# A change to a kernel

A Trainium2 kernel in Tile for eight cores. Each change is traced through the code before it is run; then its result is given, and at the end why.

## The inputs

From the reference program:

~~~python
kernel_name = 'mk_xattn_ffn_d1_seqx_r4_9c4b88'
~~~

The reference program's inputs, by name, type and shape, before any split over the cores:

~~~text
x: bfloat16 [2, 1024, 256]
ctx_1024: bfloat16 [2, 77, 256]
L0_xattn_q_w: bfloat16 [256, 256]
L0_xattn_q_b: bfloat16 [256]
L0_xattn_kv_w: bfloat16 [512, 256]
L0_xattn_kv_b: bfloat16 [512]
L0_xattn_qn_w: bfloat16 [16]
L0_xattn_qn_b: bfloat16 [16]
L0_xattn_kn_w: bfloat16 [16]
L0_xattn_kn_b: bfloat16 [16]
L0_xattn_out_w: bfloat16 [256, 256]
L0_xattn_out_b: bfloat16 [256]
L0_ffn_gate_w: bfloat16 [256, 8]
L0_ffn_w1: bfloat16 [8, 256, 1024]
L0_ffn_b1: bfloat16 [8, 1024]
L0_ffn_w2: bfloat16 [8, 1024, 256]
L0_ffn_b2: bfloat16 [8, 256]
~~~

## The kernel

This version passes the check below. Parts that the changes do not touch are left out, as marked.

~~~python
import numpy as np
import ml_dtypes
import concourse.bass as bass
import concourse.tile as tile
from concourse import mybir
from concourse.dve_ops import TENSOR_SCALAR_MUL_SAT as COPY
from concourse.libnrt import get_dma_mask_from_physical
from concourse.replica_groups import PhysicalAddress, logical_to_physical_core_id
BF = mybir.dt.bfloat16
F16 = mybir.dt.float16
F32 = mybir.dt.float32
U32 = mybir.dt.uint32
I32 = mybir.dt.int32
AF = mybir.ActivationFunctionType
ALU = mybir.AluOpType
AX = mybir.AxisListType
ENG = mybir.EngineType
H, HD, S2, D, F, E = 16, 16, 77, 256, 1024, 8
NF = F // 128
NS = 512
CAP = 256
WHY = "top-2 picks of 256 tokens: a count is in 1..256 after the clamp, an offset in 0..512"
def input_shard_spec():
    return {
        "x": ("core_a", ("core_b", "hbm"), None),
        "ctx_1024": ("core_a", None, None),
    }
def _consts():
    ident = np.eye(128, dtype=np.float32)
    g = np.arange(128) // HD
    cmat = ident - (g[:, None] == g[None, :]) / HD
    i = np.arange(128)
    utri = (i[:, None] < i[None, :]).astype(np.float32)
    mask = g[:, None] == np.arange(8)[None, :]
    early = np.concatenate([ident, cmat], 1).astype(ml_dtypes.bfloat16)
    late = np.concatenate([utri, mask], 1).astype(ml_dtypes.bfloat16)
    return early, late
def _rope():
    inv = 1.0 / 10000.0 ** (np.arange(0, HD, 2, dtype=np.float64) / HD)
    tab = np.zeros((8, 128, 2, 2, HD), np.float32)
    for r in range(8):
        pos = (r % 4) * 256 + 2 * np.arange(128)[:, None] + np.arange(2)[None]
        ang = (pos[..., None].astype(np.float32) * inv.astype(np.float32)).astype(np.float64)
        tab[r, :, 0, :, 0::2] = tab[r, :, 0, :, 1::2] = np.cos(ang) * 0.25
        tab[r, :, 1, :, 0::2] = -np.sin(ang) * 0.25
        tab[r, :, 1, :, 1::2] = np.sin(ang) * 0.25
    return tab.reshape(8 * 128, 4 * HD)
def kernel(tc, ins, outs):
# ... lines 49 to 56 left out
    with (
        tc.tile_pool(name="w", bufs=1) as W,
        tc.tile_pool(name="wk", bufs=2) as K,
        tc.tile_pool(name="ps", bufs=6, space=bass.MemoryType.PSUM) as P,
    ):
        x = W.tile([128, 2, D], BF, name="x")
        ctx = W.tile([S2, D], BF, name="ctx")
        kvw = W.tile([128, 4, D], BF, name="kvw")
        qw = W.tile([128, 2, D], BF, name="qw")
        ow = W.tile([128, 2, D], BF, name="ow")
        ce = W.tile([128, 256], BF, name="ce")
        cl = W.tile([128, 128 + 8], BF, name="cl")
        iota = W.tile([128, NS], F16, name="iota")
        rope = W.tile([128, 2, 2, HD], F32, name="rope")
        nrow = W.tile([1, 4, HD], BF, name="nrow")
        qb = W.tile([128, 2], BF, name="qb")
        kvb = W.tile([128, 2], BF, name="kvb")
        obc = W.tile([128, 2], BF, name="obc")
        vb = W.tile([1, D], BF, name="vb")
        ob = W.tile([1, D], BF, name="ob")
        gw = W.tile([128, 2, E], BF, name="gw")
        b1r = W.tile([128, 128], BF, name="b1r")
        b2 = W.tile([E, D], BF, name="b2")
        w1 = [W.tile([128, 2, F], BF, name=f"w1_{e}") for e in range(E)]
        w2 = [W.tile([128, NF, D], BF, name=f"w2_{e}") for e in range(E)]
# ... lines 82 to 109 left out
        ident, cmat = ce[:, 0:128], ce[:, 128:256]
        utri = cl[:, 0:128]
        kmask = W.tile([128, 8, S2], BF, name="kmask")
        R2 = range(2)
        def bank(shape, dt=F32, tag="p", bufs=None, name="pt"):
            return P.tile(shape, dt, tag=tag, name=name, **({"bufs": bufs} if bufs else {}))
        hv = lambda ap: ap.rearrange("p (h d) -> p h d", h=H)
        def rstd(dst, src, epscol, scale=1.0):
            nc.scalar.activation(out=dst, in_=src, func=AF.Ln, bias=epscol, scale=scale)
            nc.scalar.activation(out=dst, in_=dst, func=AF.Exp, scale=-0.5)
        def hilo(dst, src):
            nc.vector.tensor_copy(out=dst[..., 0, :], in_=src)
            nc.vector.tensor_tensor(out=dst[..., 1, :], in0=src, in1=dst[..., 0, :], op=ALU.subtract)
        ones = W.tile([128, 128], BF, name="ones")
        c256 = W.tile([128, 128], BF, name="c256")
        eps = W.tile([128, 2], F32, name="eps")
        kpad = W.tile([S2, H, 32], BF, name="kpad")
        vaug = W.tile([S2, H, 17], BF, name="vaug")
        qpad = [W.tile([128, H, 32], BF, name=f"qpad{t}") for t in R2]
        sel = W.tile([128, 2, E, CAP], BF, name="sel")
        yT = W.tile([128, 2, NS + CAP], BF, name="yT")
        landing = W.tile([128, 8, 2, D], BF, name="landing")
        iota8 = W.tile([128, E], U32, name="iota8")
        clamp = W.tile([1, 2, E], F32, name="clamp")
        xn = W.tile([128, 2, D], BF, name="xn")
        mv1 = W.tile([128, 2, 2], F32, name="mv1")
        rs1 = W.tile([128, 2], F32, name="rs1")
        qwT = W.tile([128, 2, D], BF, name="qwT")
        owT = W.tile([128, 2, D], BF, name="owT")
        kwT = W.tile([128, 2, D], BF, name="kwT")
        vwT = W.tile([128, 2, D], BF, name="vwT")
        ctxT = W.tile([128, 2, S2], BF, name="ctxT")
        xnT = [W.tile([128, 2, 128], BF, name=f"xnT{t}") for t in R2]
        xT = [W.tile([128, 2, 128], BF, name=f"xT{t}") for t in R2]
        nw = W.tile([128, 4, HD], BF, name="nw")
        qbr = W.tile([1, D], BF, name="qbr")
        kbr = W.tile([1, D], BF, name="kbr")
        def wT(src, dst, rhs, eng):
            ps = bank([128, 2, 2, 128])
            for ch in R2:
                for o in R2:
                    nc.tensor.matmul(ps[:, ch, o, :], lhsT=src[:, o, ch * 128 : ch * 128 + 128], rhs=rhs, start=True, stop=True)
            eng(out=dst[:], in_=ps[:].rearrange("p c o n -> p c (o n)"))
        def tr2(src, dst, eng):
            ps = bank([128, 2, 128], BF)
            for ch in R2:
                nc.tensor.transpose(ps[:, ch, :], src(ch), ident)
            eng(out=dst[:], in_=ps[:])
        junk = W.tile([128, 512], BF, name="junk")
        vcopy, acopy = nc.vector.tensor_copy, nc.scalar.copy
# ... lines 160 to 162 left out
        with tc.manual_schedule(engines={ENG.PE, ENG.DVE, ENG.Activation, ENG.Pool}):
# ... lines 164 to 173 left out
            nc.vector.memset(qpad[0][:], 0.0)
            nc.vector.memset(qpad[1][:], 0.0)
            acc = [bank([128, 512], tag="acc", bufs=2, name=f"acc{t}") for t in R2]
            accd = [acc[t][:, 0:D] for t in R2]
            def warm(n, to=acc[0], cols=512):
                for _ in range(n):
                    nc.tensor.matmul(to[:, 0:cols], lhsT=ones[:], rhs=junk[:, 0:cols], start=True, stop=True, skip_group_check=True)
            warm(7)
            for t in R2:
                st = K.tile([128, 6], F32, name="st")
                nc.vector.bn_stats(out=st[:], in_=x[:, t, :])
                nc.vector.bn_aggr(out=mv1[:, t, :], in_=st[:])
                rstd(rs1[:, t : t + 1], mv1[:, t, 1:2], eps[:, 0:1])
# ... lines 187 to 192 left out
            acopy(out=ctxT[:], in_=ps[:, :, 0:S2])
            def centred_row(b, dst):
                ps = bank([1, D])
                for o in R2:
                    nc.tensor.matmul(ps[:, o * 128 : o * 128 + 128], lhsT=b[:, o : o + 1], rhs=cmat, start=True, stop=True)
                acopy(out=dst[:], in_=ps[:])
# ... lines 199 to 202 left out
            for t in R2:
                q = bank([128, D])
                qps.append(q)
                for ch in R2:
                    nc.tensor.matmul(q[:], lhsT=xnT[t][:, ch, :], rhs=qwT[:, ch, :], start=ch == 0, stop=False)
                nc.tensor.matmul(q[:], lhsT=ones[0:1, :], rhs=qbr[:], start=False, stop=True)
            wT(kvw[:, 0:2], kwT, cmat, acopy)
            centred_row(kvb, kbr)
            kps = bank([S2, D])
            for ch in R2:
                nc.tensor.matmul(kps[:], lhsT=ctxT[:, ch, :], rhs=kwT[:, ch, :], start=ch == 0, stop=False)
            nc.tensor.matmul(kps[:], lhsT=ones[0:1, 0:S2], rhs=kbr[:], start=False, stop=True)
            nps = bank([128, 4, HD])
            nc.tensor.matmul(nps[:], lhsT=ones[0:1, :], rhs=nrow[:], start=True, stop=True)
            vcopy(out=nw[:], in_=nps[:])
            def square(src, n, name):
                sq = W.tile([n, D], F32, name=name)
                nc.scalar.activation(out=sq[:], in_=src, func=AF.Square)
                return sq
            def headsum(sq, n, name):
                ms = W.tile([n, H], F32, name=name)
                nc.vector.reduce_sum(out=ms[:], in_=sq[:].rearrange("p (h d) -> p h d", h=H), axis=AX.X)
                return ms
            def headrs(ms, n, name):
                rs = W.tile([n, H], F32, name=name)
                rstd(rs[:], ms[:], eps[0:n, 1:2], 1.0 / HD)
                return rs
            for t in R2:
                nc.tensor.matmul(accd[t], lhsT=ident, rhs=x[:, t, :], start=True, stop=False, skip_group_check=True)
            tabA = W.tile([128, 2, HD], BF, name="tabA")
            tabB = W.tile([128, 2, HD], BF, name="tabB")
            tabR = W.tile([128, 2, HD], BF, name="tabR")
            tmpR = W.tile([128, 2, HD], F32, name="tmpR")
            tmpS = W.tile([128, 2, HD], F32, name="tmpS")
            nsw = W.tile([128, 2, HD], BF, name="nsw")
# ... lines 238 to 247 left out
            kt = W.tile([S2, H, HD], BF, name="kt")
            kc = W.tile([S2, H, HD], BF, name="kc")
            hk = lambda ap: ap.unsqueeze(1).to_broadcast([S2, H, HD])
            hb = lambda ap: ap.unsqueeze(1).to_broadcast([128, H, HD])
            qc = [W.tile([128, H, HD], BF, name=f"qc{t}") for t in R2]
            qsb = [W.tile([128, H, HD], BF, name=f"qsb{t}") for t in R2]
            qsw = [W.tile([128, H, HD], BF, name=f"qsw{t}") for t in R2]
            t1 = [W.tile([128, H, HD], BF, name=f"t1{t}") for t in R2]
            t2 = [W.tile([128, H, HD], BF, name=f"t2{t}") for t in R2]
            qrs = [None, None]
            def q_in(t):
                q = qps[t]
                acopy(out=qsb[t][:], in_=hv(q[:]))
                q4 = q[:].rearrange("p (h i two) -> p h i two", h=H, two=2)
                s4 = qsw[t][:].rearrange("p h (i two) -> p h i two", two=2)
                for s in R2:
                    acopy(out=s4[:, :, :, s], in_=q4[:, :, :, 1 - s])
            def q_rope(t):
                nc.vector.tensor_tensor(out=t1[t][:], in0=qsb[t][:], in1=hb(tabA[:, t, :]), op=ALU.mult)
                nc.vector.tensor_tensor(out=t2[t][:], in0=qsw[t][:], in1=hb(tabB[:, t, :]), op=ALU.mult)
                nc.vector.tensor_add(out=t1[t][:], in0=t1[t][:], in1=t2[t][:])
            def q_out(t):
                nc.vector.tensor_tensor(out=t1[t][:], in0=t1[t][:], in1=qrs[t][:].unsqueeze(2).to_broadcast([128, H, HD]), op=ALU.mult)
                nc.vector.tensor_tensor(out=qc[t][:], in0=t1[t][:], in1=hb(tabR[:, t, :]), op=ALU.add)
                nc.gpsimd.tensor_copy(out=qpad[t][:, :, 0:HD], in_=qc[t][:])
            q0sq = square(qps[0][:], 128, "q0sq")
            q0m = headsum(q0sq, 128, "q0m")
            q1sq = square(qps[1][:], 128, "q1sq")
            q_in(0)
            ksq = square(kps[:], S2, "ksq")
            q1m = headsum(q1sq, 128, "q1m")
            km = headsum(ksq, S2, "km")
            qrs[0] = headrs(q0m, 128, "q0r")
            krs = headrs(km, S2, "kr")
            q_rope(0)
            nc.vector.tensor_tensor(out=kt[:], in0=hv(kps[:]), in1=krs[:].unsqueeze(2).to_broadcast([S2, H, HD]), op=ALU.mult)
            nc.vector.tensor_tensor(out=kt[:], in0=kt[:], in1=hk(nw[0:S2, 0, :]), op=ALU.mult)
            nc.vector.tensor_tensor(out=kc[:], in0=kt[:], in1=hk(nw[0:S2, 1, :]), op=ALU.add)
            nc.gpsimd.tensor_copy(out=kpad[:, :, 0:HD], in_=kc[:])
            q_in(1)
            kT = W.tile([128, 2, S2], BF, name="kT")
            kbd = [W.tile([128, 8, S2], BF, name=f"kbd{hh}") for hh in R2]
            kTp = W.tile([128, 4, S2], BF, name="kTp")
            ps = bank([128, 2, S2 + 1], BF)
            for hh in R2:
                nc.tensor.transpose(ps[:, hh, 0:S2], kc[:, 8 * hh : 8 * hh + 8, :], ident[0:S2, 0:S2])
            acopy(out=kT[:], in_=ps[:, :, 0:S2])
            tr2(lambda ch: x[:, 0, ch * 128 : ch * 128 + 128], xT[0], acopy)
            tr2(lambda ch: x[:, 1, ch * 128 : ch * 128 + 128], xT[1], acopy)
            qrs[1] = headrs(q1m, 128, "q1r")
            nc.gpsimd.tensor_tensor(out=kbd[1][:], in0=kmask[:], in1=kT[:, 1, :].unsqueeze(1).to_broadcast([128, 8, S2]), op=ALU.mult)
            q_out(0)
            nc.vector.tensor_tensor(out=kbd[0][:], in0=kmask[:], in1=kT[:, 0, :].unsqueeze(1).to_broadcast([128, 8, S2]), op=ALU.mult)
            qT = [W.tile([128, 2, 128], BF, name=f"qT{t}") for t in R2]
            tr2(lambda ch: qc[0][:, 8 * ch : 8 * ch + 8, :], qT[0], acopy)
            q_rope(1)
            q_out(1)
            ps = bank([128, 4, S2 + 1], BF)
            for hg in range(4):
                nc.tensor.transpose(ps[:, hg, 0:S2], kpad[:, 4 * hg : 4 * hg + 4, :], ident[0:S2, 0:S2])
            acopy(out=kTp[:], in_=ps[:, :, 0:S2])
            def maxima(t, hqs):
                for hq in hqs:
                    hh, h0 = hq // 2, (hq % 2) * 4
                    s1 = bank([128, 4, S2])
                    nc.tensor.matmul(s1[:], lhsT=qT[t][:, hh, :], rhs=kbd[hh][:, h0 : h0 + 4, :], start=True, stop=True)
                    nc.vector.reduce_max(out=qpad[t][:, 4 * hq : 4 * hq + 4, HD : HD + 1], in_=s1[:], axis=AX.X)
            qTp = [W.tile([128, 4, 128], BF, name=f"qTp{t}") for t in R2]
            pT = [W.tile([S2, 4, 4, 128], BF, name=f"pT{t}") for t in R2]
            def qpadT(t, eng):
                ps = bank([128, 4, 128], BF)
                for hg in range(4):
                    nc.tensor.transpose(ps[:, hg, :], qpad[t][:, 4 * hg : 4 * hg + 4, :], ident)
                eng(out=qTp[t][:], in_=ps[:])
            def scores(t, g):
                sT = bank([S2, 4, 128])
                for hg in range(4):
                    nc.tensor.matmul(sT[:, hg, :], lhsT=kTp[32 * g : 32 * g + 32, hg, :], rhs=qTp[t][32 * g : 32 * g + 32, hg, :], start=True, stop=True)
                nc.scalar.activation(out=pT[t][:, g], in_=sT[:], func=AF.Exp)
            oT = [W.tile([128, 2, 128], BF, name=f"oT{t}") for t in R2]
            on = [W.tile([128, H, HD], BF, name=f"on{t}") for t in R2]
            def values(t, o, g):
                for hg in range(4):
                    h = 4 * hg + g
                    nc.tensor.matmul(o[:, h, :], lhsT=pT[t][:, g, hg, :], rhs=vaug[:, h, :], start=True, stop=True)
            def normalise(t, o):
                ors = K.tile([128, H], F32, name="ors")
                nc.vector.reciprocal(out=ors[:], in_=o[:, :, 16])
                nc.vector.tensor_tensor(out=on[t][:], in0=o[:, :, 0:HD], in1=ors[:].unsqueeze(2).to_broadcast([128, H, HD]), op=ALU.mult)
            ghl = W.tile([128, 2, 2, E], BF, name="ghl")
            Ghl = W.tile([128, 2, 2, E], BF, name="Ghl")
            obg = W.tile([1, 2, E], BF, name="obg")
            gwc = W.tile([128, 2, E], F32, name="gwc")
            Gf = W.tile([128, 2, E], F32, name="Gf")
            obf = W.tile([1, E], F32, name="obf")
            maxima(0, range(4))
            tr2(lambda ch: qc[1][:, 8 * ch : 8 * ch + 8, :], qT[1], acopy)
            wT(kvw[:, 2:4], vwT, ident, acopy)
            maxima(1, range(2))
            qpadT(0, acopy)
            maxima(1, range(2, 4))
            scores(0, 0)
            scores(0, 1)
            vps = bank([S2, D])
            for ch in R2:
                nc.tensor.matmul(vps[:], lhsT=ctxT[:, ch, :], rhs=vwT[:, ch, :], start=ch == 0, stop=False)
            nc.tensor.matmul(vps[:], lhsT=ones[0:1, 0:S2], rhs=vb[:], start=False, stop=True)
            scores(0, 2)
            gmean = bank([128, E])
            for ch in R2:
                nc.tensor.matmul(gmean[:], lhsT=c256[:], rhs=gw[:, ch, :], start=ch == 0, stop=ch == 1)
            qpadT(1, vcopy)
            nc.vector.tensor_tensor(out=gwc[:], in0=gw[:], in1=gmean[:].unsqueeze(1).to_broadcast([128, 2, E]), op=ALU.subtract)
            vcopy(out=vaug[:, :, 0:HD], in_=hv(vps[:]))
            hilo(ghl, gwc[:])
            scores(0, 3)
            scores(1, 0)
            scores(1, 1)
            gps = bank([128, 3, E])
            for c in R2:
                for i in range(4):
                    nc.tensor.matmul(gps[:, c, :], lhsT=ow[:, i // 2, c * 128 : c * 128 + 128], rhs=ghl[:, i // 2, i % 2, :], start=i == 0, stop=i == 3)
            for i in range(4):
                nc.tensor.matmul(gps[0:1, 2, :], lhsT=obc[:, i // 2 : i // 2 + 1], rhs=ghl[:, i // 2, i % 2, :], start=i == 0, stop=i == 3)
            o0 = bank([128, H, 17])
            for g in range(4):
                values(0, o0, g)
            vcopy(out=Gf[:], in_=gps[:, 0:2, :])
            vcopy(out=obf[:], in_=gps[0:1, 2, :])
            normalise(0, o0)
            hilo(Ghl, Gf[:])
            hilo(obg, obf[:])
            scores(1, 2)
            wT(ow, owT, ident, vcopy)
            lg = bank([128, 2, E], name="lg")
            for t in R2:
                for i in range(4):
                    nc.tensor.matmul(lg[:, t, :], lhsT=xT[t][:, i // 2, :], rhs=ghl[:, i // 2, i % 2, :], start=t == 0 and i == 0, stop=False, skip_group_check=True)
            scores(1, 3)
            tr2(lambda ch: on[0][:, 8 * ch : 8 * ch + 8, :], oT[0], vcopy)
            for t in R2:
                for i in R2:
                    nc.tensor.matmul(lg[:, t, :], lhsT=ones[0:1, :], rhs=obg[:, i, :], start=False, stop=False, skip_group_check=True)
                nc.tensor.matmul(accd[t], lhsT=ones[0:1, :], rhs=ob[:], start=False, stop=False, skip_group_check=True)
            def project(t):
                for i in range(4):
                    nc.tensor.matmul(lg[:, t, :], lhsT=oT[t][:, i // 2, :], rhs=Ghl[:, i // 2, i % 2, :], start=False, stop=i == 3, skip_group_check=True)
                for ch in R2:
                    nc.tensor.matmul(accd[t], lhsT=oT[t][:, ch, :], rhs=owT[:, ch, :], start=False, stop=ch == 1, skip_group_check=True)
            project(0)
            cm = W.tile([128, 2, 2, 2, E], BF, name="cm")
            mm = W.tile([128, 2, E], BF, name="mm")
            top = W.tile([128, 2, 8], F32, name="top")
            tix = W.tile([128, 2, 8], U32, name="tix")
            dl = W.tile([128, 2], F32, name="dl")
            mv2 = W.tile([128, 2, 2], F32, name="mv2")
            rs2 = W.tile([128, 2], F32, name="rs2")
            xn2 = W.tile([128, 2, D], BF, name="xn2")
            g12 = W.tile([128, 2, 2], F32, name="g12")
            ge = W.tile([128, 2], F32, name="ge")
            slot = W.tile([128, 2, E], F32, name="slot")
            ints = W.tile([1, 2, E], I32, name="ints")
            i8 = iota8[:].unsqueeze(1).to_broadcast([128, 2, E])
            cnt = bank([1, 2, E])
            pos = bank([128, 3, E])
            def pick(e):
                for t in R2:
                    w = CAP if t else 128
                    nc.vector.tensor_scalar(out=sel[:, t, e, 0:w], in0=iota[:, 0:w], scalar1=slot[:, t, e : e + 1], scalar2=None, op0=ALU.is_equal)
            def choose(t):
                nc.vector.max(out=top[:, t, :], in_=lg[:, t, :])
                nc.vector.max_index(out=tix[:, t, :], in_max=top[:, t, :], in_values=lg[:, t, :])
                nc.vector.tensor_tensor(out=dl[:, t : t + 1], in0=top[:, t, 1:2], in1=top[:, t, 0:1], op=ALU.subtract)
                tb = tix[:, t, 0:2].unsqueeze(2).to_broadcast([128, 2, E])
                nc.vector.tensor_tensor(out=cm[:, t, :, 0, :], in0=i8, in1=tb, op=ALU.is_equal)
                nc.vector.tensor_tensor(out=cm[:, t, :, 1, :], in0=i8, in1=tb, op=ALU.is_gt)
                nc.vector.tensor_add(out=mm[:, t], in0=cm[:, t, 0, 0, :], in1=cm[:, t, 1, 0, :])
            def count(t):
                for i in R2:
                    nc.tensor.matmul(pos[:, t, :], lhsT=utri, rhs=cm[:, t, i, 0, :], start=t + i == 0, stop=False, skip_group_check=True)
                if t:
                    for i in R2:
                        nc.tensor.matmul(pos[:, 1, :], lhsT=ones[:], rhs=cm[:, 0, i, 0, :], start=False, stop=i == 1, skip_group_check=True)
                for i in R2:
                    nc.tensor.matmul(cnt[:], lhsT=ones[:, 0:1], rhs=cm[:, t, i], start=t + i == 0, stop=t + i == 2)
            def stats(t):
                st = K.tile([128, 6], F32, name="st")
                nc.vector.bn_stats(out=st[:], in_=accd[t])
                nc.vector.scalar_tensor_tensor(out=slot[:, t, :], in0=pos[:, t, :], scalar=1.0, in1=mm[:, t, :], op0=ALU.add, op1=ALU.mult)
                nc.vector.bn_aggr(out=mv2[:, t, :], in_=st[:])
                rstd(rs2[:, t : t + 1], mv2[:, t, 1:2], eps[:, 0:1])
                nc.scalar.activation(out=ge[:, t : t + 1], in_=dl[:, t : t + 1], func=AF.Exp, scale=rs2[:, t : t + 1])
            def apply(t):
                nc.vector.tensor_scalar(out=xn2[:, t, :], in0=accd[t], scalar1=mv2[:, t, 0:1], scalar2=rs2[:, t : t + 1], op0=ALU.subtract, op1=ALU.mult)
            o1 = bank([128, H, 17])
            for g in range(4):
                values(1, o1, g)
            choose(0)
            normalise(1, o1)
            tr2(lambda ch: on[1][:, 8 * ch : 8 * ch + 8, :], oT[1], acopy)
            count(0)
            stats(0)
            project(1)
            choose(1)
            count(1)
            apply(0)
            stats(1)
            nc.vector.tensor_tensor(out=ints[:], in0=cnt[:], in1=clamp[:], op=ALU.max)
            pick(0)
            apply(1)
            pick(1)
            nc.vector.tensor_scalar(out=g12[:, :, 1], in0=ge[:], scalar1=1.0, scalar2=None, op0=ALU.add)
            nc.vector.reciprocal(out=g12[:, :, 0], in_=g12[:, :, 1])
            nc.vector.tensor_tensor(out=g12[:, :, 1], in0=ge[:], in1=g12[:, :, 0], op=ALU.mult)
            dummy = W.tile([128, 1], F32, name="dummy")
            nc.scalar.activation(out=dummy[:], in_=ge[:, 1:2], func=AF.Gelu)
            def load(eng, ap, hi):
                _, vals = nc.values_load_multi_w_load_instructions(ap, engines=[eng], min_val=0, max_val=hi, skip_runtime_bounds_check_because=WHY)
                return vals
            iv = ints[:].rearrange("p a e -> p (a e)")
            pe_n = load(ENG.PE, iv[:, 0:E], CAP)
            act_n = load(ENG.Activation, iv[:, 0:E], CAP)
            dve_v = load(ENG.DVE, iv, NS)
            hT = [W.tile([128, NF, CAP], BF, name=f"hT{i}") for i in R2]
            xg = [W.tile([128, 2, CAP], BF, name=f"xg{i}") for i in range(3)]
            s_ev = tc.alloc_semaphore("s_ev")
            sg = W.tile([128, 2, NS], BF, name="sg")
            sgT = W.tile([128, 4, 2, 128], BF, name="sgT")
            cst = {eng: [getattr(nc, eng).to_reg(v) for v in vs] for eng, vs in (("tensor", (1,)), ("scalar", (1, CAP, 2)), ("vector", (1, CAP, 2, NS + CAP)))}
            def shapes(e):
                r1, r2 = nc.tensor.shape_register(2 * e), nc.tensor.shape_register(2 * e + 1)
                c1, = cst["tensor"]
                one = (c1, c1)
                nc.tensor.move_shape([r1, r2], [[(c1, pe_n[e]), one, one, one], [(0, pe_n[e]), one, one, one]])
                ra = nc.scalar.shape_register(e)
                c1, cap, c2 = cst["scalar"]
                one = (c1, c1)
                nc.scalar.move_shape([ra], [[(c1, act_n[e]), (cap, c2), one, one]])
                rv, ry = nc.vector.shape_register(2 * e), nc.vector.shape_register(2 * e + 1)
                c1, cap, c2, wide = cst["vector"]
                one = (c1, c1)
                nc.vector.move_shape([rv, ry], [[(c1, dve_v[e]), (cap, c2), one, one], [(c1, dve_v[e]), (wide, c2), one, one]])
                return r1, r2, ra, rv, ry
            def gather(e):
                r1, _, ra, rv, _ = rg[e]
                ps = bank([128, 2, CAP], name="ga")
                for ch in R2:
                    for t in R2:
                        nc.tensor.matmul(ps[:, ch, :].shape_from_register(r1), lhsT=xn2[:, t, ch * 128 : ch * 128 + 128], rhs=sel[:, t, e, :].shape_from_register(r1), start=t == 0, stop=t == 1)
                if e < 2:
                    vcopy(out=xg[e % 3][:].shape_from_register(rv), in_=ps[:].shape_from_register(rv))
                else:
                    nc.scalar.activation(out=xg[e % 3][:].shape_from_register(ra), in_=ps[:].shape_from_register(ra), func=AF.Copy)
            def up(e):
                r1, r2, ra, _, _ = rg[e]
                for b in range(4):
                    ps = bank([128, 2, CAP], name="up")
                    for j in R2:
                        f = 2 * b + j
                        for ch in R2:
                            nc.tensor.matmul(ps[:, j, :].shape_from_register(r1), lhsT=w1[e][:, ch, f * 128 : f * 128 + 128], rhs=xg[e % 3][:, ch, :].shape_from_register(r1), start=j + ch == 0, stop=False, skip_group_check=True)
                        nc.tensor.matmul(ps[:, j, :].shape_from_register(r1), lhsT=b1r[:], rhs=ident[:, e * NF + f : e * NF + f + 1].to_broadcast([128, CAP]).shape_from_register(r2), start=False, stop=True, skip_group_check=True)
                    nc.scalar.activation(out=hT[e % 2][:, 2 * b : 2 * b + 2, :].shape_from_register(ra), in_=ps[:].shape_from_register(ra), func=AF.Gelu)
            def down(e):
                r1, _, _, rv, ry = rg[e]
                ps = bank([128, 2, CAP], name="dn")
                for h in R2:
                    for f in range(NF):
                        nc.tensor.matmul(ps[:, h, :].shape_from_register(r1), lhsT=w2[e][:, f, h * 128 : h * 128 + 128], rhs=hT[e % 2][:, f, :].shape_from_register(r1), start=f == 0, stop=f == NF - 1)
                with tc.tile_critical(name=f"ev{e}", done={(s_ev, 1): [yT, ps]}):
                    nc.vector.custom_op(COPY, out=yT[:, :, bass.ds(dve_v[E + e], CAP)].shape_from_register(ry), in0=ps[:].shape_from_register(rv), s0=1.0, s1=1.0, imm2=3.38e38).then_inc(s_ev, 1)
            gateb = W.tile([128, 2, E], BF, name="gateb")
            gm = W.tile([128, 2, 2, E], F32, name="gm")
            psum = W.tile([128, 3, E], F32, name="psum")
            pall = W.tile([128, 2, E], F32, name="pall")
            pm = W.tile([128, 2, 2, E], F32, name="pm")
            place = W.tile([128, 2, 2], F32, name="place")
            gateT = W.tile([E, 2, 128], BF, name="gateT")
            def scatter_places():
                nc.gpsimd.tensor_tensor(out=gm[:], in0=cm[:, :, :, 0, :], in1=g12[:].unsqueeze(3).to_broadcast([128, 2, 2, E]), op=ALU.mult)
                nc.gpsimd.tensor_tensor(out=gateb[:], in0=gm[:, :, 0], in1=gm[:, :, 1], op=ALU.add)
                nc.gpsimd.tensor_tensor(out=pall[:], in0=psum[:, 0:2, :], in1=psum[:, 2, :].unsqueeze(1).to_broadcast([128, 2, E]), op=ALU.add)
                nc.gpsimd.tensor_tensor(out=pm[:], in0=cm[:, :, :, 0, :], in1=pall[:].unsqueeze(2).to_broadcast([128, 2, 2, E]), op=ALU.mult)
            oh = [[W.tile([128, NS], BF, name=f"oh{t}{i}") for i in R2] for t in R2]
            def scatter_rows(t):
                for i in R2:
                    nc.vector.tensor_scalar(out=oh[t][i][:], in0=iota[:], scalar1=place[:, t, i : i + 1], scalar2=g12[:, t, i : i + 1], op0=ALU.is_equal, op1=ALU.mult)
                nc.vector.tensor_add(out=sg[:, t, :], in0=oh[t][0][:], in1=oh[t][1][:])
            def scatter_matrix(t):
                ps = bank([128, 4, 128], BF)
                for k in range(4):
                    nc.tensor.transpose(ps[:, k, :], sg[:, t, k * 128 : k * 128 + 128], ident)
                vcopy(out=sgT[:, :, t, :], in_=ps[:])
            def gate_transposed():
                nc.vector.reduce_sum(out=place[:], in_=pm[:], axis=AX.X)
                ps = bank([E, 2, 128], BF)
                for t in R2:
                    nc.tensor.transpose(ps[:, t, :], gateb[:, t, :], ident)
                vcopy(out=gateT[:], in_=ps[:])
            def gate_bias():
                for t in R2:
                    nc.tensor.matmul(accd[t], lhsT=gateT[:, t, :], rhs=b2[:], start=False, stop=False, skip_group_check=True)
            def all_places():
                for u in range(4):
                    nc.tensor.matmul(pos[:, 2, :], lhsT=ones[:], rhs=cm[:, u // 2, u % 2, 1, :], start=False, stop=u == 3, skip_group_check=True)
                nc.vector.tensor_scalar(out=psum[:], in0=pos[:], scalar1=0.5, scalar2=None, op0=ALU.add)
            rg = {}
# ... lines 555 to 558 left out
            pick(2)
            extra = {
                0: [all_places], 1: [scatter_places], 2: [gate_transposed], 3: [lambda: scatter_rows(0)], 4: [gate_bias, lambda: scatter_rows(1)],
                5: [lambda: scatter_matrix(0)], 6: [lambda: scatter_matrix(1)],
            }
            for e in range(E + 1):
# ... lines 565 to 575 left out
        ys = W.tile([128, 4, D], BF, name="ys")
# ... lines 577 to 584 left out
        res = W.tile([128, 2, D], BF, name="res")
# ... lines 586 to 617 left out
~~~

## The check

Each version is built for the chip and then run in the instruction-level simulator with its race detector on. The run must end, and the outputs must be finite and agree with the reference within bounds. A version can fail by a data race, a semaphore race, a deadlock, NaN or inf, wrong values, a read of memory that it has not written, or a refusal by the build. The simulator fills memory that was never written with NaN and refuses most reads of bytes that still belong to an earlier tile. Tile gives a tile its slot at its first write; tiles of one tag take their slots in the order in which the code first writes them, while other ready work may be reordered; a deadlock over slots is found when the kernel is built. The race detector takes semaphore waits and drains, with what follows from them, as order. Queue order serves between TensorE's matmuls and transposes, except in the row-tile case below; on another engine it does not order a compute instruction's write after an earlier compute instruction's read, whatever the distance. It also counts as data races, when nothing orders them, two engines on one PSUM bank and 32-partition quadrant, reads included; two matmuls from different row tiles of one tiling mode into one bank and quadrant; and two Pool instructions in which different Q7 cores both read or both write the same 16 partitions, the cores being counted from each operand's start partition. A wait on an engine's compute instruction covers its earlier compute instructions. Most reads of SBUF or PSUM bytes last written under another tensor's name are refused, padding included.

## Change 1, to the kernel above

~~~diff
--- before.py
+++ after.py
@@ -175,10 +175,10 @@
             nc.vector.memset(qpad[1][:], 0.0)
             acc = [bank([128, 512], tag="acc", bufs=2, name=f"acc{t}") for t in R2]
             accd = [acc[t][:, 0:D] for t in R2]
-            def warm(n, to=acc[0], cols=512):
+            def warm(n, cols=256, start=False):
                 for _ in range(n):
-                    nc.tensor.matmul(to[:, 0:cols], lhsT=ones[:], rhs=junk[:, 0:cols], start=True, stop=True, skip_group_check=True)
-            warm(7)
+                    nc.tensor.matmul(acc[0][:, 512 - cols :], lhsT=ones[:], rhs=junk[:, 0:cols], start=start, stop=False, skip_group_check=True)
+            warm(7, 512, True)
             for t in R2:
                 st = K.tile([128, 6], F32, name="st")
                 nc.vector.bn_stats(out=st[:], in_=x[:, t, :])
@@ -206,27 +206,42 @@
                 for ch in R2:
                     nc.tensor.matmul(q[:], lhsT=xnT[t][:, ch, :], rhs=qwT[:, ch, :], start=ch == 0, stop=False)
                 nc.tensor.matmul(q[:], lhsT=ones[0:1, :], rhs=qbr[:], start=False, stop=True)
-            wT(kvw[:, 0:2], kwT, cmat, acopy)
+            sq = [W.tile([128, D], F32, name=f"q{t}sq") for t in R2]
+            ksq = W.tile([S2, D], F32, name="ksq")
+            qm = W.tile([128, 2, H], F32, name="qm")
+            qr = W.tile([128, 2, H], F32, name="qr")
+            km = W.tile([S2, H], F32, name="km")
+            kr = W.tile([S2, H], F32, name="kr")
+            qsb = [W.tile([128, H, HD], BF, name=f"qsb{t}") for t in R2]
+            qsw = [W.tile([128, H, HD], BF, name=f"qsw{t}") for t in R2]
+            def square(dst, src):
+                nc.scalar.activation(out=dst[:], in_=src, func=AF.Square)
+            def headsum(dst, src):
+                nc.vector.reduce_sum(out=dst, in_=src[:].rearrange("p (h d) -> p h d", h=H), axis=AX.X)
+            def swapped(t, s):
+                q4 = qps[t][:].rearrange("p (h i two) -> p h i two", h=H, two=2)
+                s4 = qsw[t][:].rearrange("p h (i two) -> p h i two", two=2)
+                acopy(out=s4[:, :, :, s], in_=q4[:, :, :, 1 - s])
+            square(sq[0], qps[0][:])
+            square(sq[1], qps[1][:])
+            headsum(qm[:, 0, :], sq[0])
+            wT(kvw[:, 0:2], kwT, cmat, vcopy)
             centred_row(kvb, kbr)
+            nps = bank([128, 4, HD])
+            nc.tensor.matmul(nps[:], lhsT=ones[0:1, :], rhs=nrow[:], start=True, stop=True)
+            vcopy(out=nw[:], in_=nps[:])
+            headsum(qm[:, 1, :], sq[1])
+            acopy(out=qsb[0][:], in_=hv(qps[0][:]))
+            swapped(0, 0)
+            swapped(0, 1)
             kps = bank([S2, D])
             for ch in R2:
                 nc.tensor.matmul(kps[:], lhsT=ctxT[:, ch, :], rhs=kwT[:, ch, :], start=ch == 0, stop=False)
             nc.tensor.matmul(kps[:], lhsT=ones[0:1, 0:S2], rhs=kbr[:], start=False, stop=True)
-            nps = bank([128, 4, HD])
-            nc.tensor.matmul(nps[:], lhsT=ones[0:1, :], rhs=nrow[:], start=True, stop=True)
-            vcopy(out=nw[:], in_=nps[:])
-            def square(src, n, name):
-                sq = W.tile([n, D], F32, name=name)
-                nc.scalar.activation(out=sq[:], in_=src, func=AF.Square)
-                return sq
-            def headsum(sq, n, name):
-                ms = W.tile([n, H], F32, name=name)
-                nc.vector.reduce_sum(out=ms[:], in_=sq[:].rearrange("p (h d) -> p h d", h=H), axis=AX.X)
-                return ms
-            def headrs(ms, n, name):
-                rs = W.tile([n, H], F32, name=name)
-                rstd(rs[:], ms[:], eps[0:n, 1:2], 1.0 / HD)
-                return rs
+            square(ksq, kps[:])
+            acopy(out=qsb[1][:], in_=hv(qps[1][:]))
+            nc.scalar.activation(out=qr[:], in_=qm[:], func=AF.Ln, bias=eps[:, 1:2], scale=1.0 / HD)
+            swapped(1, 0)
             for t in R2:
                 nc.tensor.matmul(accd[t], lhsT=ident, rhs=x[:, t, :], start=True, stop=False, skip_group_check=True)
             tabA = W.tile([128, 2, HD], BF, name="tabA")
@@ -250,41 +265,30 @@
             hk = lambda ap: ap.unsqueeze(1).to_broadcast([S2, H, HD])
             hb = lambda ap: ap.unsqueeze(1).to_broadcast([128, H, HD])
             qc = [W.tile([128, H, HD], BF, name=f"qc{t}") for t in R2]
-            qsb = [W.tile([128, H, HD], BF, name=f"qsb{t}") for t in R2]
-            qsw = [W.tile([128, H, HD], BF, name=f"qsw{t}") for t in R2]
             t1 = [W.tile([128, H, HD], BF, name=f"t1{t}") for t in R2]
             t2 = [W.tile([128, H, HD], BF, name=f"t2{t}") for t in R2]
-            qrs = [None, None]
-            def q_in(t):
-                q = qps[t]
-                acopy(out=qsb[t][:], in_=hv(q[:]))
-                q4 = q[:].rearrange("p (h i two) -> p h i two", h=H, two=2)
-                s4 = qsw[t][:].rearrange("p h (i two) -> p h i two", two=2)
-                for s in R2:
-                    acopy(out=s4[:, :, :, s], in_=q4[:, :, :, 1 - s])
-            def q_rope(t):
-                nc.vector.tensor_tensor(out=t1[t][:], in0=qsb[t][:], in1=hb(tabA[:, t, :]), op=ALU.mult)
-                nc.vector.tensor_tensor(out=t2[t][:], in0=qsw[t][:], in1=hb(tabB[:, t, :]), op=ALU.mult)
+            def q_mults(t, eng):
+                eng.tensor_tensor(out=t1[t][:], in0=qsb[t][:], in1=hb(tabA[:, t, :]), op=ALU.mult)
+                if t == 0:
+                    headsum(km[:], ksq)
+                eng.tensor_tensor(out=t2[t][:], in0=qsw[t][:], in1=hb(tabB[:, t, :]), op=ALU.mult)
+            def q_scaled(t):
                 nc.vector.tensor_add(out=t1[t][:], in0=t1[t][:], in1=t2[t][:])
+                nc.vector.tensor_tensor(out=t1[t][:], in0=t1[t][:], in1=qr[:, t, :].unsqueeze(2).to_broadcast([128, H, HD]), op=ALU.mult)
             def q_out(t):
-                nc.vector.tensor_tensor(out=t1[t][:], in0=t1[t][:], in1=qrs[t][:].unsqueeze(2).to_broadcast([128, H, HD]), op=ALU.mult)
                 nc.vector.tensor_tensor(out=qc[t][:], in0=t1[t][:], in1=hb(tabR[:, t, :]), op=ALU.add)
-                nc.gpsimd.tensor_copy(out=qpad[t][:, :, 0:HD], in_=qc[t][:])
-            q0sq = square(qps[0][:], 128, "q0sq")
-            q0m = headsum(q0sq, 128, "q0m")
-            q1sq = square(qps[1][:], 128, "q1sq")
-            q_in(0)
-            ksq = square(kps[:], S2, "ksq")
-            q1m = headsum(q1sq, 128, "q1m")
-            km = headsum(ksq, S2, "km")
-            qrs[0] = headrs(q0m, 128, "q0r")
-            krs = headrs(km, S2, "kr")
-            q_rope(0)
-            nc.vector.tensor_tensor(out=kt[:], in0=hv(kps[:]), in1=krs[:].unsqueeze(2).to_broadcast([S2, H, HD]), op=ALU.mult)
+            q_mults(0, nc.vector)
+            nc.scalar.activation(out=kr[:], in_=km[:], func=AF.Ln, bias=eps[0:S2, 1:2], scale=1.0 / HD)
+            nc.scalar.activation(out=qr[:], in_=qr[:], func=AF.Exp, scale=-0.5)
+            nc.scalar.activation(out=kr[:], in_=kr[:], func=AF.Exp, scale=-0.5)
+            swapped(1, 1)
+            q_mults(1, nc.gpsimd)
+            q_scaled(0)
+            nc.vector.tensor_tensor(out=kt[:], in0=hv(kps[:]), in1=kr[:].unsqueeze(2).to_broadcast([S2, H, HD]), op=ALU.mult)
             nc.vector.tensor_tensor(out=kt[:], in0=kt[:], in1=hk(nw[0:S2, 0, :]), op=ALU.mult)
             nc.vector.tensor_tensor(out=kc[:], in0=kt[:], in1=hk(nw[0:S2, 1, :]), op=ALU.add)
+            q_out(0)
             nc.gpsimd.tensor_copy(out=kpad[:, :, 0:HD], in_=kc[:])
-            q_in(1)
             kT = W.tile([128, 2, S2], BF, name="kT")
             kbd = [W.tile([128, 8, S2], BF, name=f"kbd{hh}") for hh in R2]
             kTp = W.tile([128, 4, S2], BF, name="kTp")
@@ -292,16 +296,14 @@
             for hh in R2:
                 nc.tensor.transpose(ps[:, hh, 0:S2], kc[:, 8 * hh : 8 * hh + 8, :], ident[0:S2, 0:S2])
             acopy(out=kT[:], in_=ps[:, :, 0:S2])
-            tr2(lambda ch: x[:, 0, ch * 128 : ch * 128 + 128], xT[0], acopy)
-            tr2(lambda ch: x[:, 1, ch * 128 : ch * 128 + 128], xT[1], acopy)
-            qrs[1] = headrs(q1m, 128, "q1r")
             nc.gpsimd.tensor_tensor(out=kbd[1][:], in0=kmask[:], in1=kT[:, 1, :].unsqueeze(1).to_broadcast([128, 8, S2]), op=ALU.mult)
-            q_out(0)
             nc.vector.tensor_tensor(out=kbd[0][:], in0=kmask[:], in1=kT[:, 0, :].unsqueeze(1).to_broadcast([128, 8, S2]), op=ALU.mult)
             qT = [W.tile([128, 2, 128], BF, name=f"qT{t}") for t in R2]
             tr2(lambda ch: qc[0][:, 8 * ch : 8 * ch + 8, :], qT[0], acopy)
-            q_rope(1)
+            q_scaled(1)
             q_out(1)
+            for t in R2:
+                nc.gpsimd.tensor_copy(out=qpad[t][:, :, 0:HD], in_=qc[t][:])
             ps = bank([128, 4, S2 + 1], BF)
             for hg in range(4):
                 nc.tensor.transpose(ps[:, hg, 0:S2], kpad[:, 4 * hg : 4 * hg + 4, :], ident[0:S2, 0:S2])
@@ -342,26 +344,28 @@
             obf = W.tile([1, E], F32, name="obf")
             maxima(0, range(4))
             tr2(lambda ch: qc[1][:, 8 * ch : 8 * ch + 8, :], qT[1], acopy)
-            wT(kvw[:, 2:4], vwT, ident, acopy)
+            tr2(lambda ch: x[:, 0, ch * 128 : ch * 128 + 128], xT[0], acopy)
             maxima(1, range(2))
             qpadT(0, acopy)
             maxima(1, range(2, 4))
             scores(0, 0)
+            wT(kvw[:, 2:4], vwT, ident, vcopy)
             scores(0, 1)
+            qpadT(1, vcopy)
+            scores(0, 2)
             vps = bank([S2, D])
             for ch in R2:
                 nc.tensor.matmul(vps[:], lhsT=ctxT[:, ch, :], rhs=vwT[:, ch, :], start=ch == 0, stop=False)
             nc.tensor.matmul(vps[:], lhsT=ones[0:1, 0:S2], rhs=vb[:], start=False, stop=True)
-            scores(0, 2)
+            vcopy(out=vaug[:, :, 0:HD], in_=hv(vps[:]))
+            scores(0, 3)
             gmean = bank([128, E])
             for ch in R2:
                 nc.tensor.matmul(gmean[:], lhsT=c256[:], rhs=gw[:, ch, :], start=ch == 0, stop=ch == 1)
-            qpadT(1, vcopy)
             nc.vector.tensor_tensor(out=gwc[:], in0=gw[:], in1=gmean[:].unsqueeze(1).to_broadcast([128, 2, E]), op=ALU.subtract)
-            vcopy(out=vaug[:, :, 0:HD], in_=hv(vps[:]))
             hilo(ghl, gwc[:])
-            scores(0, 3)
             scores(1, 0)
+            wT(ow, owT, ident, vcopy)
             scores(1, 1)
             gps = bank([128, 3, E])
             for c in R2:
@@ -369,31 +373,31 @@
                     nc.tensor.matmul(gps[:, c, :], lhsT=ow[:, i // 2, c * 128 : c * 128 + 128], rhs=ghl[:, i // 2, i % 2, :], start=i == 0, stop=i == 3)
             for i in range(4):
                 nc.tensor.matmul(gps[0:1, 2, :], lhsT=obc[:, i // 2 : i // 2 + 1], rhs=ghl[:, i // 2, i % 2, :], start=i == 0, stop=i == 3)
+            vcopy(out=Gf[:], in_=gps[:, 0:2, :])
+            vcopy(out=obf[:], in_=gps[0:1, 2, :])
+            hilo(Ghl, Gf[:])
+            hilo(obg, obf[:])
             o0 = bank([128, H, 17])
             for g in range(4):
                 values(0, o0, g)
-            vcopy(out=Gf[:], in_=gps[:, 0:2, :])
-            vcopy(out=obf[:], in_=gps[0:1, 2, :])
             normalise(0, o0)
-            hilo(Ghl, Gf[:])
-            hilo(obg, obf[:])
             scores(1, 2)
-            wT(ow, owT, ident, vcopy)
+            tr2(lambda ch: x[:, 1, ch * 128 : ch * 128 + 128], xT[1], vcopy)
+            scores(1, 3)
             lg = bank([128, 2, E], name="lg")
             for t in R2:
                 for i in range(4):
                     nc.tensor.matmul(lg[:, t, :], lhsT=xT[t][:, i // 2, :], rhs=ghl[:, i // 2, i % 2, :], start=t == 0 and i == 0, stop=False, skip_group_check=True)
-            scores(1, 3)
             tr2(lambda ch: on[0][:, 8 * ch : 8 * ch + 8, :], oT[0], vcopy)
             for t in R2:
                 for i in R2:
                     nc.tensor.matmul(lg[:, t, :], lhsT=ones[0:1, :], rhs=obg[:, i, :], start=False, stop=False, skip_group_check=True)
                 nc.tensor.matmul(accd[t], lhsT=ones[0:1, :], rhs=ob[:], start=False, stop=False, skip_group_check=True)
             def project(t):
+                for ch in R2:
+                    nc.tensor.matmul(accd[t], lhsT=oT[t][:, ch, :], rhs=owT[:, ch, :], start=False, stop=ch == 1, skip_group_check=True)
                 for i in range(4):
                     nc.tensor.matmul(lg[:, t, :], lhsT=oT[t][:, i // 2, :], rhs=Ghl[:, i // 2, i % 2, :], start=False, stop=i == 3, skip_group_check=True)
-                for ch in R2:
-                    nc.tensor.matmul(accd[t], lhsT=oT[t][:, ch, :], rhs=owT[:, ch, :], start=False, stop=ch == 1, skip_group_check=True)
             project(0)
             cm = W.tile([128, 2, 2, 2, E], BF, name="cm")
             mm = W.tile([128, 2, E], BF, name="mm")
@@ -405,6 +409,8 @@
             xn2 = W.tile([128, 2, D], BF, name="xn2")
             g12 = W.tile([128, 2, 2], F32, name="g12")
             ge = W.tile([128, 2], F32, name="ge")
+            nm = W.tile([128, 2], F32, name="nm")
+            cst = {eng: [getattr(nc, eng).to_reg(v) for v in vs] for eng, vs in (("tensor", (1,)), ("scalar", (1, CAP, 2)), ("vector", (1, CAP, 2, NS + CAP)))}
             slot = W.tile([128, 2, E], F32, name="slot")
             ints = W.tile([1, 2, E], I32, name="ints")
             i8 = iota8[:].unsqueeze(1).to_broadcast([128, 2, E])
@@ -414,10 +420,10 @@
                 for t in R2:
                     w = CAP if t else 128
                     nc.vector.tensor_scalar(out=sel[:, t, e, 0:w], in0=iota[:, 0:w], scalar1=slot[:, t, e : e + 1], scalar2=None, op0=ALU.is_equal)
-            def choose(t):
+            def choose(t, mid=lambda: None):
                 nc.vector.max(out=top[:, t, :], in_=lg[:, t, :])
+                mid()
                 nc.vector.max_index(out=tix[:, t, :], in_max=top[:, t, :], in_values=lg[:, t, :])
-                nc.vector.tensor_tensor(out=dl[:, t : t + 1], in0=top[:, t, 1:2], in1=top[:, t, 0:1], op=ALU.subtract)
                 tb = tix[:, t, 0:2].unsqueeze(2).to_broadcast([128, 2, E])
                 nc.vector.tensor_tensor(out=cm[:, t, :, 0, :], in0=i8, in1=tb, op=ALU.is_equal)
                 nc.vector.tensor_tensor(out=cm[:, t, :, 1, :], in0=i8, in1=tb, op=ALU.is_gt)
@@ -430,50 +436,47 @@
                         nc.tensor.matmul(pos[:, 1, :], lhsT=ones[:], rhs=cm[:, 0, i, 0, :], start=False, stop=i == 1, skip_group_check=True)
                 for i in R2:
                     nc.tensor.matmul(cnt[:], lhsT=ones[:, 0:1], rhs=cm[:, t, i], start=t + i == 0, stop=t + i == 2)
+            def slots(t):
+                nc.vector.scalar_tensor_tensor(out=slot[:, t, :], in0=pos[:, t, :], scalar=1.0, in1=mm[:, t, :], op0=ALU.add, op1=ALU.mult)
+            st2 = [W.tile([128, 6], F32, name=f"st2{t}") for t in R2]
             def stats(t):
-                st = K.tile([128, 6], F32, name="st")
-                nc.vector.bn_stats(out=st[:], in_=accd[t])
-                nc.vector.scalar_tensor_tensor(out=slot[:, t, :], in0=pos[:, t, :], scalar=1.0, in1=mm[:, t, :], op0=ALU.add, op1=ALU.mult)
-                nc.vector.bn_aggr(out=mv2[:, t, :], in_=st[:])
+                nc.vector.bn_aggr(out=mv2[:, t, :], in_=st2[t][:])
                 rstd(rs2[:, t : t + 1], mv2[:, t, 1:2], eps[:, 0:1])
-                nc.scalar.activation(out=ge[:, t : t + 1], in_=dl[:, t : t + 1], func=AF.Exp, scale=rs2[:, t : t + 1])
             def apply(t):
-                nc.vector.tensor_scalar(out=xn2[:, t, :], in0=accd[t], scalar1=mv2[:, t, 0:1], scalar2=rs2[:, t : t + 1], op0=ALU.subtract, op1=ALU.mult)
+                nc.vector.scalar_tensor_tensor(out=nm[:, t : t + 1], in0=mv2[:, t, 0:1], scalar=-1.0, in1=rs2[:, t : t + 1], op0=ALU.mult, op1=ALU.mult)
+                nc.scalar.activation(out=xn2[:, t, :], in_=accd[t], func=AF.Identity, scale=rs2[:, t : t + 1], bias=nm[:, t : t + 1])
             o1 = bank([128, H, 17])
             for g in range(4):
                 values(1, o1, g)
-            choose(0)
+            nc.vector.bn_stats(out=st2[0][:], in_=accd[0])
+            choose(0, lambda: stats(0))
+            apply(0)
             normalise(1, o1)
-            tr2(lambda ch: on[1][:, 8 * ch : 8 * ch + 8, :], oT[1], acopy)
+            tr2(lambda ch: on[1][:, 8 * ch : 8 * ch + 8, :], oT[1], vcopy)
             count(0)
-            stats(0)
+            slots(0)
             project(1)
-            choose(1)
+            nc.vector.bn_stats(out=st2[1][:], in_=accd[1])
+            choose(1, lambda: stats(1))
             count(1)
-            apply(0)
-            stats(1)
+            apply(1)
+            nc.scalar.preload_act_table_set("gelu_and_others")
             nc.vector.tensor_tensor(out=ints[:], in0=cnt[:], in1=clamp[:], op=ALU.max)
+            slots(1)
             pick(0)
-            apply(1)
-            pick(1)
-            nc.vector.tensor_scalar(out=g12[:, :, 1], in0=ge[:], scalar1=1.0, scalar2=None, op0=ALU.add)
-            nc.vector.reciprocal(out=g12[:, :, 0], in_=g12[:, :, 1])
-            nc.vector.tensor_tensor(out=g12[:, :, 1], in0=ge[:], in1=g12[:, :, 0], op=ALU.mult)
-            dummy = W.tile([128, 1], F32, name="dummy")
-            nc.scalar.activation(out=dummy[:], in_=ge[:, 1:2], func=AF.Gelu)
             def load(eng, ap, hi):
                 _, vals = nc.values_load_multi_w_load_instructions(ap, engines=[eng], min_val=0, max_val=hi, skip_runtime_bounds_check_because=WHY)
                 return vals
             iv = ints[:].rearrange("p a e -> p (a e)")
             pe_n = load(ENG.PE, iv[:, 0:E], CAP)
+            dve_n = load(ENG.DVE, iv[:, 0:E], CAP)
             act_n = load(ENG.Activation, iv[:, 0:E], CAP)
-            dve_v = load(ENG.DVE, iv, NS)
+            pick(1)
             hT = [W.tile([128, NF, CAP], BF, name=f"hT{i}") for i in R2]
             xg = [W.tile([128, 2, CAP], BF, name=f"xg{i}") for i in range(3)]
             s_ev = tc.alloc_semaphore("s_ev")
             sg = W.tile([128, 2, NS], BF, name="sg")
             sgT = W.tile([128, 4, 2, 128], BF, name="sgT")
-            cst = {eng: [getattr(nc, eng).to_reg(v) for v in vs] for eng, vs in (("tensor", (1,)), ("scalar", (1, CAP, 2)), ("vector", (1, CAP, 2, NS + CAP)))}
             def shapes(e):
                 r1, r2 = nc.tensor.shape_register(2 * e), nc.tensor.shape_register(2 * e + 1)
                 c1, = cst["tensor"]
@@ -486,7 +489,7 @@
                 rv, ry = nc.vector.shape_register(2 * e), nc.vector.shape_register(2 * e + 1)
                 c1, cap, c2, wide = cst["vector"]
                 one = (c1, c1)
-                nc.vector.move_shape([rv, ry], [[(c1, dve_v[e]), (cap, c2), one, one], [(c1, dve_v[e]), (wide, c2), one, one]])
+                nc.vector.move_shape([rv, ry], [[(c1, dve_n[e]), (cap, c2), one, one], [(c1, dve_n[e]), (wide, c2), one, one]])
                 return r1, r2, ra, rv, ry
             def gather(e):
                 r1, _, ra, rv, _ = rg[e]
@@ -515,7 +518,7 @@
                     for f in range(NF):
                         nc.tensor.matmul(ps[:, h, :].shape_from_register(r1), lhsT=w2[e][:, f, h * 128 : h * 128 + 128], rhs=hT[e % 2][:, f, :].shape_from_register(r1), start=f == 0, stop=f == NF - 1)
                 with tc.tile_critical(name=f"ev{e}", done={(s_ev, 1): [yT, ps]}):
-                    nc.vector.custom_op(COPY, out=yT[:, :, bass.ds(dve_v[E + e], CAP)].shape_from_register(ry), in0=ps[:].shape_from_register(rv), s0=1.0, s1=1.0, imm2=3.38e38).then_inc(s_ev, 1)
+                    nc.vector.custom_op(COPY, out=yT[:, :, bass.ds(dve_o[e], CAP)].shape_from_register(ry), in0=ps[:].shape_from_register(rv), s0=1.0, s1=1.0, imm2=3.38e38).then_inc(s_ev, 1)
             gateb = W.tile([128, 2, E], BF, name="gateb")
             gm = W.tile([128, 2, 2, E], F32, name="gm")
             psum = W.tile([128, 3, E], F32, name="psum")
@@ -547,6 +550,12 @@
             def gate_bias():
                 for t in R2:
                     nc.tensor.matmul(accd[t], lhsT=gateT[:, t, :], rhs=b2[:], start=False, stop=False, skip_group_check=True)
+            def gate_values():
+                nc.vector.tensor_tensor(out=dl[:], in0=top[:, :, 1], in1=top[:, :, 0], op=ALU.subtract)
+                nc.vector.tensor_tensor(out=ge[:], in0=dl[:], in1=rs2[:], op=ALU.mult)
+                nc.scalar.activation(out=ge[:], in_=ge[:], func=AF.Tanh, scale=0.5)
+                for i in R2:
+                    nc.gpsimd.tensor_scalar(out=g12[:, :, i], in0=ge[:], scalar1=0.5 if i else -0.5, scalar2=0.5, op0=ALU.mult, op1=ALU.add)
             def all_places():
                 for u in range(4):
                     nc.tensor.matmul(pos[:, 2, :], lhsT=ones[:], rhs=cm[:, u // 2, u % 2, 1, :], start=False, stop=u == 3, skip_group_check=True)
@@ -556,9 +565,10 @@
             gather(0)
             rg[1] = shapes(1)
             gather(1)
+            dve_o = load(ENG.DVE, iv[:, E:], NS)
             pick(2)
             extra = {
-                0: [all_places], 1: [scatter_places], 2: [gate_transposed], 3: [lambda: scatter_rows(0)], 4: [gate_bias, lambda: scatter_rows(1)],
+                0: [all_places, gate_values], 1: [scatter_places], 2: [gate_transposed], 3: [lambda: scatter_rows(0)], 4: [gate_bias, lambda: scatter_rows(1)],
                 5: [lambda: scatter_matrix(0)], 6: [lambda: scatter_matrix(1)],
             }
             for e in range(E + 1):
~~~

### Trace

1. Hunks in diff order.
 - `warm`: new signature, no `to`; writes `acc[0][:, 512 - cols :]`, `start` an argument, `stop=False`. Bank of `acc[0]`.
 - Q/K block: `square`, `headsum` rewritten, `swapped` taken out of `q_in`; new tiles `qm`, `qr`; `kwT` copy moves to DVE; `nps` goes before `kps`. Tag "p".
 - Rope block: `q_mults`, `q_scaled`, `q_out`; t=1 products go to Pool.
 - `xT[0]`, `xT[1]` transposes move later; `qpad` copies on Pool move later.
 - Middle: `wT` of `vwT` and `owT`, `vps`, `gps`, `o0` reordered; `project` swaps its two loops.
 - Router: `nm`, `st2`, `slots`; `apply` moves to ACT; `cst` moves up; a table preload is added.
 - Register loads split into `dve_n` and `dve_o`.
 - Gates: exp/reciprocal becomes Tanh in `gate_values`, run in `extra[0]`.

2. `warm`. `warm(7, 512, True)` writes columns 0..511 seven times, each with `start=True`, so every element is set. Does a later default call damage `accd[0]`? It writes `acc[0][:, 256:]` with `start=False`, while `accd[0]` is columns 0..255. It adds or overwrites in its own columns only, and clears no bits. The Trainium skill's PSUM page says that a first matmul clears the bank's bits; the residual's `start=True` therefore clears both halves, and a later warm write merely overwrites columns 256 up. Nothing printed reads those columns. Any other calls of `warm` in lines left out are not judged.

3. Q/K statistics. `headsum(qm[:, 0, :], sq[0])` and `headsum(qm[:, 1, :], sq[1])` fill all of `qm` [128, 2, 16]. `activation(out=qr[:], in_=qm[:], func=AF.Ln, bias=eps[:, 1:2]...)` comes after both in the code. `ksq` is written by `square(ksq, kps[:])`; `headsum(km[:], ksq)` sits inside `q_mults(0, nc.vector)`, before the `kr` Ln. Both Exp steps with -0.5 precede the readers `q_scaled(0)` and the first `kt` product. The scale 1/HD and the eps column match the old `headrs`. No read precedes its writer.

4. Swapped copies. `swapped(0,0)`, `swapped(0,1)` precede `q_mults(0, ...)`. `swapped(1,0)` comes after the `qr` Ln, and `swapped(1,1)` just before `q_mults(1, nc.gpsimd)`. Both halves of each `qsw` exist before use, and `qsb[1]` is copied earlier. For t=1 only the engine changes: operands `qsb`, `qsw`, `tabA`, `tabB`, `t1`, `t2` are SBUF tiles, so Pool's lack of a PSUM port does not matter.

5. Is there a Pool core race? `t1[1]` and `t2[1]` are different outputs, every operand starts at partition 0, so core k keeps partitions 16k..16k+15 throughout. `kpad` and `kc` have 77 partitions, also from 0. The DVE add in `q_scaled(1)` takes its inputs from Pool; Tile supplies that wait from the tile access. Closed.

6. Does the arithmetic of rope hold? t1 = q·A + swapped q·B, times `qr[:, t, :]` broadcast, plus `tabR`: the same four operations as before, the scaling merely moved from `q_out` into `q_scaled`. `qc[0]` is complete before its transpose. The Pool copies into `qpad` come after `q_out(1)`, before `qpadT(0)`, and `maxima` writes only column HD.

7. PSUM slots, tag "p", six. From `q0`: q0, q1, `kwT` bank, centred row, `nps`, `kps`. At `kps`'s first write only q1 is surely held; q0's last read, `swapped(0,1)`, is earlier. Even in strict rotation the seventh tile (`kT`'s bank) takes q0's slot and the eighth q1's, whose last read is `swapped(1,1)`, earlier again. `kps` is freed by the first `kt` product, before the twelfth tile. The middle section's banks are each evacuated by a following copy, reduction, activation or, for `gmean` and `o0`, DVE arithmetic.

8. Late section: `lg`, the `oT[0]` bank, `o1`, the `oT[1]` bank, `pos`, `cnt`, that order unchanged from before. `lg` is read last in `choose(1)`, before `gather(0)`. `cnt` is read by `ints`. `pos` lives until `all_places`, also as before the change. No added tile holds a slot across these. So the manual order on each queue likely gives no cycle either.

9. Middle reorder. `vwT` before `vps`, and `vaug` before `values(0, ...)`. `ghl` is written before `gps`. `owT` is written after `scores(1, 0)`, long before `project(0)`. `Ghl` and `obg` precede their matmuls. `xT[1]` is written just before the `lg` loop. Could an early `lg` start clear a partial sum? Only t=0, i=0 has `start`; columns for t=1 then overwrite on their first write. In `project`, `accd` and `lg` are different banks, so the swap changes no sum.

10. Router. `bn_stats(st2[0], accd[0])` follows `project(0)`. In `choose(0, ...)` the inserted `bn_aggr` falls between `max` and `max_index`; is match state lost? `max_index` receives `in_max=top[:, t, :]` as a tile, so no flop is carried over from `max`. `top` and `lg[:, 0]` are intact until `max_index`; `project(1)` writes `lg` later and Tile serialises that bank.

11. `apply`: nm = (mean·-1)·rs2, then Identity(accd·rs2 + nm) = (accd - mean)·rs2. The Trainium skill's ScalarE page gives `func(scale * in + bias)` with [128,1] pointer operands, and ScalarE may read PSUM. `xn2` is an SBUF bf16 tile. DVE `bn_stats` and the ACT read share a bank, but the ACT read needs `rs2` and `nm`, which derive from `bn_stats`, so they cannot coincide. `gate_bias` later writes the bank after both.

12. `slots(0)` reads `pos[:, 0, :]` after `count(0)`; `slots(1)` after `count(1)`; `mm` is written in each `choose`. `pick(0)` at slot columns for e=0 needs both t and follows `slots(1)`. Good.

13. Register loads. `ints` = max(cnt, clamp) is written before all loads. `iv[:, 0:E]` gives counts, `iv[:, E:]` offsets; `dve_o[e]` is the old `dve_v[E + e]`. `dve_o` is a closure name in `down`: is it bound before use? It is assigned after `gather(1)`, before the `for e in range(E + 1)` loop; the printed calls before it are gathers and shapes only. The total of DVE values stays 16. The lines of the loop are left out.

14. Gates. Old: ge = exp(d·rs2), weights 1/(1+ge) and ge/(1+ge). New: th = tanh(d·rs2/2); i=0 gives 0.5 - 0.5·th, i=1 gives 0.5 + 0.5·th. These are the same sigmoids. `dl` is [128,2] from `top[:, :, 1]` and `top[:, :, 0]`. `g12` is written by Pool in `extra[0]` and first read in `scatter_places`, `extra[1]`, same cores. Could the preload leave Tanh on a wrong table? The Trainium skill says the back end puts a load before every activation that needs one; `gelu_and_others` is a set it lists. Whether the builder method refuses anything is not shown by the printed lines.

15. Weighing. No printed line reads before its write, holds a slot past its need, or shifts a sum. The riskiest new access, if a line left out makes it, is `warm`'s unstarted write into the bank of `accd[0]`; it closes on `acc[0][:, 512 - cols :]`, disjoint from columns 0..255 at the default width. Residual doubt rests on omitted callers and the preload method. The forecast is that the version passes.

Verdict before the run: it passes the check (chance of passing: 86 in 100).

### Result

The version passed the check.

## Why change 1 passed

A near version read memory that it had not written, or went out of bounds:

~~~text
concourse.bass_interp.WorkerFailure: Worker process crashed during simulation: 1 (exit code 1), 2 (exit code 1), 3 (exit code 1), 4 (exit code 1), 5 (exit code 1), 6 (exit code 1), 7 (exit code 1), 8 (exit code 1)
Worker 1 raised RuntimeError: Attempt to read data for sbuf tensor km_282 (id: 76) accessed memory that's uninitialized
(The other workers' errors are in this exception's `raised`, and on stderr.)
~~~

From that version to this one:

~~~diff
--- before.py
+++ after.py
@@ -243,8 +243,4 @@
             nc.scalar.activation(out=qr[:], in_=qm[:], func=AF.Ln, bias=eps[:, 1:2], scale=1.0 / HD)
             swapped(1, 0)
-            nc.scalar.activation(out=kr[:], in_=km[:], func=AF.Ln, bias=eps[0:S2, 1:2], scale=1.0 / HD)
-            nc.scalar.activation(out=qr[:], in_=qr[:], func=AF.Exp, scale=-0.5)
-            nc.scalar.activation(out=kr[:], in_=kr[:], func=AF.Exp, scale=-0.5)
-            swapped(1, 1)
             for t in R2:
                 nc.tensor.matmul(accd[t], lhsT=ident, rhs=x[:, t, :], start=True, stop=False, skip_group_check=True)
@@ -283,4 +279,8 @@
                 nc.vector.tensor_tensor(out=qc[t][:], in0=t1[t][:], in1=hb(tabR[:, t, :]), op=ALU.add)
             q_mults(0, nc.vector)
+            nc.scalar.activation(out=kr[:], in_=km[:], func=AF.Ln, bias=eps[0:S2, 1:2], scale=1.0 / HD)
+            nc.scalar.activation(out=qr[:], in_=qr[:], func=AF.Exp, scale=-0.5)
+            nc.scalar.activation(out=kr[:], in_=kr[:], func=AF.Exp, scale=-0.5)
+            swapped(1, 1)
             q_mults(1, nc.gpsimd)
             q_scaled(0)
~~~

The change splits the head sum of `ksq` from the rest of the K statistics, so `km` could easily be read too early. The sum is issued inside `q_mults`, by `if t == 0:` / `headsum(km[:], ksq)`, and its only reader follows: `q_mults(0, nc.vector)` stands directly before the Ln with `out=kr[:], in_=km[:]`. The writer therefore comes first in program order, and Tile derives the cross-engine wait from DVE to ACT from that order.

In the near version the Ln on `km`, both Exp steps and `swapped(1, 1)` stood after `swapped(1, 0)`, ahead of the residual matmuls and ahead of `q_mults(0, nc.vector)`. There the Ln was traced before any write of `km`, so no earlier writer existed for Tile to wait on. The message names that tile: `km_282` "accessed memory that's uninitialized". Moving those four lines below `q_mults(0, nc.vector)` is the whole difference.

The deciding rule is that Tile takes dependencies from the order in which code issues accesses: a read issued before its first write waits for nothing. The message shows the consequence in the simulator.

On a chip. No chip run of this version is shown, and a pass in the simulator leaves that open.

The trace in hindsight. Step 3 decided it: it places `headsum(km[:], ksq)` inside `q_mults(0, nc.vector)`, before the `kr` Ln. Step 6 miscounts: the rope is five operations, two products, an add, the scaling by `qr` and the add of `tabR`, not four; its conclusion that they are the same as before stands. Step 2's "merely overwrites" holds only for the first default `warm` write after the residual's `start=True`; further ones add, in the same unread columns. Step 15 calls the `warm` write riskiest; the near run shows that the `km` order was a real risk, which step 15 does not name. The pass settles the build's acceptance of `preload_act_table_set`. Steps 2, 13 and 14 left doubts on omitted lines or an unseen method.

To carry over. When a reduction is moved into a helper that is called later, check that every reader of its result is issued after that call, since Tile gives an earlier read no wait.
